# Pacing the gpsimd queue's later embedding gathers with memsets of a scratch tile

A Trainium2 kernel in raw Bass, reviewed for correctness before it was run.

## The reference

~~~python
import numpy as np
import jax
import jax.numpy as jnp
def _softmax(x, axis=-1):
    return jax.nn.softmax(x, axis=axis)
def _gelu(x):
    return jax.nn.gelu(x, approximate=True)
def _silu(x):
    return jax.nn.silu(x)
def _sigmoid(x):
    return jax.nn.sigmoid(x)
def _layernorm(x, axis=-1, eps=1e-05):
    m = jnp.mean(x, axis=axis, keepdims=True)
    v = jnp.var(x, axis=axis, keepdims=True)
    return (x - m) / jnp.sqrt(v + eps)
def _scatter_add(tgt, idx, src, axis=0):
    return tgt.at[idx].add(src)
def _segment_sum(src, seg, n):
    return jax.ops.segment_sum(src, seg, n)
kernel_name = 'mk_dlrm_tower_d1_rec_r8_26dd7d'
def setup_inputs(seed: int=0):
    np.random.seed(seed)
    _w = jnp.asarray
    def _rec_inputs():
        import jax
        import jax.numpy as jnp
        _tk = jax.random.key(seed)
        ids = jnp.stack([jax.random.randint(jax.random.fold_in(_tk, 200 + f), (512,), 0, v, jnp.int32) for f, v in enumerate([1250, 1250, 12500, 1000, 1000, 1250, 125000, 1250, 1000, 1250, 1000, 1000, 1250, 12500, 1000, 1250, 12500, 1000, 12500, 1000, 1000, 12500, 12500, 12500, 1000, 1000])], axis=1)
        tbl_0 = 0.05 * jax.random.normal(jax.random.fold_in(_tk, 500 + 0), (1250, 128), jnp.float32)
        tbl_1 = 0.05 * jax.random.normal(jax.random.fold_in(_tk, 500 + 1), (1250, 128), jnp.float32)
        tbl_2 = 0.05 * jax.random.normal(jax.random.fold_in(_tk, 500 + 2), (12500, 128), jnp.float32)
        tbl_3 = 0.05 * jax.random.normal(jax.random.fold_in(_tk, 500 + 3), (1000, 128), jnp.float32)
        tbl_4 = 0.05 * jax.random.normal(jax.random.fold_in(_tk, 500 + 4), (1000, 128), jnp.float32)
        tbl_5 = 0.05 * jax.random.normal(jax.random.fold_in(_tk, 500 + 5), (1250, 128), jnp.float32)
        tbl_6 = 0.05 * jax.random.normal(jax.random.fold_in(_tk, 500 + 6), (125000, 128), jnp.float32)
        tbl_7 = 0.05 * jax.random.normal(jax.random.fold_in(_tk, 500 + 7), (1250, 128), jnp.float32)
        tbl_8 = 0.05 * jax.random.normal(jax.random.fold_in(_tk, 500 + 8), (1000, 128), jnp.float32)
        tbl_9 = 0.05 * jax.random.normal(jax.random.fold_in(_tk, 500 + 9), (1250, 128), jnp.float32)
        tbl_10 = 0.05 * jax.random.normal(jax.random.fold_in(_tk, 500 + 10), (1000, 128), jnp.float32)
        tbl_11 = 0.05 * jax.random.normal(jax.random.fold_in(_tk, 500 + 11), (1000, 128), jnp.float32)
        tbl_12 = 0.05 * jax.random.normal(jax.random.fold_in(_tk, 500 + 12), (1250, 128), jnp.float32)
        tbl_13 = 0.05 * jax.random.normal(jax.random.fold_in(_tk, 500 + 13), (12500, 128), jnp.float32)
        tbl_14 = 0.05 * jax.random.normal(jax.random.fold_in(_tk, 500 + 14), (1000, 128), jnp.float32)
        tbl_15 = 0.05 * jax.random.normal(jax.random.fold_in(_tk, 500 + 15), (1250, 128), jnp.float32)
        tbl_16 = 0.05 * jax.random.normal(jax.random.fold_in(_tk, 500 + 16), (12500, 128), jnp.float32)
        tbl_17 = 0.05 * jax.random.normal(jax.random.fold_in(_tk, 500 + 17), (1000, 128), jnp.float32)
        tbl_18 = 0.05 * jax.random.normal(jax.random.fold_in(_tk, 500 + 18), (12500, 128), jnp.float32)
        tbl_19 = 0.05 * jax.random.normal(jax.random.fold_in(_tk, 500 + 19), (1000, 128), jnp.float32)
        tbl_20 = 0.05 * jax.random.normal(jax.random.fold_in(_tk, 500 + 20), (1000, 128), jnp.float32)
        tbl_21 = 0.05 * jax.random.normal(jax.random.fold_in(_tk, 500 + 21), (12500, 128), jnp.float32)
        tbl_22 = 0.05 * jax.random.normal(jax.random.fold_in(_tk, 500 + 22), (12500, 128), jnp.float32)
        tbl_23 = 0.05 * jax.random.normal(jax.random.fold_in(_tk, 500 + 23), (12500, 128), jnp.float32)
        tbl_24 = 0.05 * jax.random.normal(jax.random.fold_in(_tk, 500 + 24), (1000, 128), jnp.float32)
        tbl_25 = 0.05 * jax.random.normal(jax.random.fold_in(_tk, 500 + 25), (1000, 128), jnp.float32)
        _rk = jax.random.fold_in(_tk, 7)
        r_dense_features = -0.000520686 + 1.00062 * jax.random.normal(jax.random.fold_in(_rk, 101), (512, 128), jnp.float32)
        W_top1 = 0.0405887 * jax.random.normal(jax.random.fold_in(_tk, 801), (607, 512), jnp.float32)
        W_top2 = 0.0441942 * jax.random.normal(jax.random.fold_in(_tk, 802), (512, 256), jnp.float32)
        W_top3 = 0.0625 * jax.random.normal(jax.random.fold_in(_tk, 803), (256, 1), jnp.float32)
        b_top1 = jnp.zeros((512,), jnp.float32)
        b_top2 = jnp.zeros((256,), jnp.float32)
        return (r_dense_features, ids, tbl_0, tbl_1, tbl_2, tbl_3, tbl_4, tbl_5, tbl_6, tbl_7, tbl_8, tbl_9, tbl_10, tbl_11, tbl_12, tbl_13, tbl_14, tbl_15, tbl_16, tbl_17, tbl_18, tbl_19, tbl_20, tbl_21, tbl_22, tbl_23, tbl_24, tbl_25, W_top1, b_top1, W_top2, b_top2, W_top3)
    r_dense_features, ids, tbl_0, tbl_1, tbl_2, tbl_3, tbl_4, tbl_5, tbl_6, tbl_7, tbl_8, tbl_9, tbl_10, tbl_11, tbl_12, tbl_13, tbl_14, tbl_15, tbl_16, tbl_17, tbl_18, tbl_19, tbl_20, tbl_21, tbl_22, tbl_23, tbl_24, tbl_25, W_top1, b_top1, W_top2, b_top2, W_top3 = _rec_inputs()
    def _L0_rec_setup():
        import jax, jax.numpy as jnp
        import numpy as np
        F = 26
        N = F + 1
        _TRIU_I, _TRIU_J = np.triu_indices(N, k=1)
        key = jax.random.key(seed)
        k1, k2 = jax.random.split(key)
        B, D = (2048, 128)
        dense_features = jax.random.normal(k1, (B, D), dtype=jnp.float32)
        sparse_features = jax.random.normal(k2, (B, F, D), dtype=jnp.float32)
        return {'dense_features': dense_features, 'sparse_features': sparse_features}
    _L0_rec_all = _L0_rec_setup()
    _L0_rec_in = {k: v for k, v in _L0_rec_all.items() if k in ()}
    del _L0_rec_all
    return {'r_dense_features': r_dense_features, 'ids': ids, 'tbl_0': tbl_0, 'tbl_1': tbl_1, 'tbl_2': tbl_2, 'tbl_3': tbl_3, 'tbl_4': tbl_4, 'tbl_5': tbl_5, 'tbl_6': tbl_6, 'tbl_7': tbl_7, 'tbl_8': tbl_8, 'tbl_9': tbl_9, 'tbl_10': tbl_10, 'tbl_11': tbl_11, 'tbl_12': tbl_12, 'tbl_13': tbl_13, 'tbl_14': tbl_14, 'tbl_15': tbl_15, 'tbl_16': tbl_16, 'tbl_17': tbl_17, 'tbl_18': tbl_18, 'tbl_19': tbl_19, 'tbl_20': tbl_20, 'tbl_21': tbl_21, 'tbl_22': tbl_22, 'tbl_23': tbl_23, 'tbl_24': tbl_24, 'tbl_25': tbl_25, 'W_top1': W_top1, 'b_top1': b_top1, 'W_top2': W_top2, 'b_top2': b_top2, 'W_top3': W_top3}
def reference(r_dense_features, ids, tbl_0, tbl_1, tbl_2, tbl_3, tbl_4, tbl_5, tbl_6, tbl_7, tbl_8, tbl_9, tbl_10, tbl_11, tbl_12, tbl_13, tbl_14, tbl_15, tbl_16, tbl_17, tbl_18, tbl_19, tbl_20, tbl_21, tbl_22, tbl_23, tbl_24, tbl_25, W_top1, b_top1, W_top2, b_top2, W_top3):
    import jax
    import jax.numpy as jnp
    def _L0_rec_ref(dense_features, sparse_features):
        import jax, jax.numpy as jnp
        import numpy as np
        F = 26
        N = F + 1
        _TRIU_I, _TRIU_J = np.triu_indices(N, k=1)
        combined = jnp.concatenate([dense_features[:, None, :], sparse_features], axis=1)
        interactions = jnp.einsum('bnd,bmd->bnm', combined, combined)
        interactions_flat = interactions[:, _TRIU_I, _TRIU_J]
        return jnp.concatenate([dense_features, interactions_flat], axis=1)
    e = jnp.stack([tbl_0[ids[:, 0]], tbl_1[ids[:, 1]], tbl_2[ids[:, 2]], tbl_3[ids[:, 3]], tbl_4[ids[:, 4]], tbl_5[ids[:, 5]], tbl_6[ids[:, 6]], tbl_7[ids[:, 7]], tbl_8[ids[:, 8]], tbl_9[ids[:, 9]], tbl_10[ids[:, 10]], tbl_11[ids[:, 11]], tbl_12[ids[:, 12]], tbl_13[ids[:, 13]], tbl_14[ids[:, 14]], tbl_15[ids[:, 15]], tbl_16[ids[:, 16]], tbl_17[ids[:, 17]], tbl_18[ids[:, 18]], tbl_19[ids[:, 19]], tbl_20[ids[:, 20]], tbl_21[ids[:, 21]], tbl_22[ids[:, 22]], tbl_23[ids[:, 23]], tbl_24[ids[:, 24]], tbl_25[ids[:, 25]]], axis=1)
    z = _L0_rec_ref(r_dense_features, e)
    z = z.reshape(z.shape[0], -1)
    h = jnp.concatenate([z, r_dense_features], axis=1)
    h = jnp.maximum(h @ W_top1 + b_top1, 0.0)
    h = jnp.maximum(h @ W_top2 + b_top2, 0.0)
    y = h @ W_top3
    return y
_drawn_inputs = setup_inputs
def setup_inputs(seed=0):
    import zlib
    import numpy as np
    out = dict(_drawn_inputs(seed))
    spreads = {'b_top1': (0.0, 0.1), 'b_top2': (0.0, 0.1)}
    factors = {}
    for name, (base, spread) in spreads.items():
        noise = np.random.default_rng([zlib.crc32(name.encode()), seed]).standard_normal(out[name].shape)
        drawn = base * np.exp(spread * noise) if base else spread * noise
        out[name] = jnp.asarray(drawn.astype(out[name].dtype))
    for name, factor in factors.items():
        out[name] = (out[name] * factor).astype(out[name].dtype)
    return out
~~~

## The kernel before

This version passed the check below.

~~~python
from contextlib import ExitStack
import numpy as np
import concourse.bass as bass
from concourse import mybir
ALU = mybir.AluOpType
ACT = mybir.ActivationFunctionType
F32 = mybir.dt.float32
F32R = mybir.dt.float32r
BF16 = mybir.dt.bfloat16
I32 = mybir.dt.int32
I16 = mybir.dt.int16
P = 128
B = 512
D = 128
F = 26
N = F + 1
NPAD = 32
RUN = 4
TILES = B // P
BANK = 512
H1, H2 = 512, 256
M1, M2 = H1 // P, H2 // P
ONEHOT_TABLES = [4, 10, 11, 19, 20, 24, 25, 3, 8, 14, 0]
VP = 125
CHUNKS = [8] * 10 + [10]
CH = max(CHUNKS)
SIZES = sorted(set(CHUNKS))
FIRST_COLUMN = {c: sum(x + 1 for x in SIZES if x < c) for c in SIZES}
ROW_COLUMNS = sum(c + 1 for c in SIZES)
BEFORE_TABLE = [sum(c - 1 for c in CHUNKS[:h]) for h in range(len(CHUNKS))]
VP_A = VP // 16 * 16
NOH = len(ONEHOT_TABLES)
TABLE_RING = 4
WORK_RING = 2
ROWS_RING = 3
GATHERED = [f for f in range(F) if f not in ONEHOT_TABLES]
SOURCES = [f + 1 for f in GATHERED]
GROUPS = [(t, SOURCES[i:i + 4]) for t in range(TILES) for i in range(0, len(SOURCES), 4)]
GROUPS[-1:] = [(TILES - 1, GROUPS[-1][1][:-1]), (TILES - 1, GROUPS[-1][1][-1:])]
AFTER_LOOKUP = [[], [], [0], [], [1], [2], [], [3], [4], [], [5]]
IN_GRAM = [6, 7]
BEFORE_GRAM = [[], [10, 11]]
AT_END = [[8, 9], [12]]
LAST = [13, 14, 15, 16]
ORDER = sum(AFTER_LOOKUP, []) + IN_GRAM
for _t in range(TILES - 2):
    ORDER += BEFORE_GRAM[_t] + AT_END[_t]
ORDER += LAST
assert ORDER == list(range(len(GROUPS)))
GROUPS_UP_TO = [sum(t <= tile for t, _ in GROUPS) for tile in range(TILES)]
WARM_UP = 14
HIGH, LOW = PARTS = range(2)
TRI = 3
TRIANGLE = []
_at = 0
for _i in range(0, N, TRI):
    TRIANGLE.append((_i, N - 1 - _i, _at))
    _at += TRI * (N - 1 - _i)
ZC = -(-_at // P)
ZUSED = _at
FIRST_COPIES = sum(at < P for _, _, at in TRIANGLE)
FIRST_ROWS = FIRST_COPIES * TRI
BY_VECTOR = len(TRIANGLE) - 2
def runs(features):
    out = []
    for slot, n in enumerate(features):
        if out and out[-1][1] + out[-1][2] == n:
            out[-1][2] += 1
        else:
            out.append([slot, n, 1])
    return out
def packed_w1(w1):
    first_row = [D + sum(N - 1 - a for a in range(i)) for i in range(N)]
    packed = np.zeros((ZC * P, H1), w1.dtype)
    for i, length, at in TRIANGLE:
        for u in range(TRI):
            left = N - 1 - (i + u)
            packed[at + u * length:at + u * length + left] = w1[first_row[i + u]:first_row[i + u] + left]
    chunks = list(packed.reshape(ZC, P, H1)) + [w1[0:D], w1[w1.shape[0] - D:]]
    return np.ascontiguousarray(np.stack(chunks, axis=1))
def build(nc, dense_by_column, ids, ids_by_table, tables, w1, w2, columns, identity, table_rows, out):
    with ExitStack() as ctx:
        def sb(name, shape, dt):
            return ctx.enter_context(nc.sbuf_tensor(name, shape, dt))
        def sem(name):
            return ctx.enter_context(nc.semaphore(name))
        ident_sb = sb("ident_sb", [P, P], F32)
        row_id = sb("row_id", [P, ROW_COLUMNS], F32)
        distance = sb("distance", [VP, B], F32)
        ident = ident_sb[:, :]
        zeros = sb("zeros", [P, BANK], BF16)
        ids_sb = sb("ids_sb", [P, TILES, F], I32)
        dense_sb = sb("dense_sb", [D, B], F32)
        rows_sb = sb("rows_sb", [P, ROWS_RING, len(GATHERED), D], F32)
        xt = sb("xt", [P, B // RUN, N, RUN], F32)
        table_sb = sb("table_sb", [VP, TABLE_RING, CH * D], F32)
        parts_sb = [sb(f"part{i}_sb", [VP, WORK_RING, CH * D], F32R) for i in PARTS]
        idrow = sb("idrow", [P, TABLE_RING, B], I16)
        onehot = sb("onehot", [VP, WORK_RING, CH, B], F32R)
        zz = sb("zz", [P, N + 1, NPAD], F32)
        z = sb("z", [P, ZC * P], F32)
        zt = sb("zt", [P, 2, ZC, P], F32)
        h1 = sb("h1", [P, 2, M1, P], F32)
        h2 = sb("h2", [P, TILES, M2, P], F32)
        w1_sb = sb("w1_sb", [P, ZC + 2, H1], F32)
        w1d = sb("w1d", [P, H1], F32)
        w2_sb = sb("w2_sb", [P, M1, H2], F32)
        columns_sb = sb("columns_sb", [P, M1 + 2 * M2], F32)
        b1_sb = columns_sb[:, 0:M1]
        b2_sb = columns_sb[:, M1:M1 + M2]
        w3_sb = columns_sb[:, M1 + M2:M1 + 2 * M2]
        y_sb = sb("y_sb", [P, P], F32)
        def bank(name, banks=1):
            return ctx.enter_context(nc.psum_tensor(name, [P, banks, BANK], F32))
        ps_a = bank("ps_a", 2)
        ps_rows = bank("ps_rows", 2)
        ps_gram = bank("ps_gram", 2)
        ps_z = bank("ps_z")
        ps_h2 = bank("ps_h2")
        SPB = NPAD // 2
        ids_landed = sem("ids_landed")
        ident_landed = sem("ident_landed")
        row_id_landed = sem("row_id_landed")
        dense_landed = sem("dense_landed")
        w1_landed = sem("w1_landed")
        layers_landed = sem("layers_landed")
        idrow_landed = [sem(f"idrow_landed{i}") for i in range(TABLE_RING)]
        table_landed = [sem(f"table_landed{i}") for i in range(TABLE_RING)]
        group_landed = [sem(f"group_landed{g}") for g in range(len(GROUPS))]
        zeros_ready = sem("zeros_ready")
        gram_zeroed = sem("gram_zeroed")
        w1d_summed = sem("w1d_summed")
        onehot_ready = sem("onehot_ready")
        last_onehot_ready = sem("last_onehot_ready")
        dense_copied = sem("dense_copied")
        distance_ready = sem("distance_ready")
        part_ready = [sem(f"part{i}_ready") for i in PARTS]
        lookup_done = sem("lookup_done")
        lookup_copied = sem("lookup_copied")
        group_turned = sem("group_turned")
        group_copied = sem("group_copied")
        gram_done = sem("gram_done")
        blocks_turned = sem("blocks_turned")
        first_chunk_packed = sem("first_chunk_packed")
        triangle_packed = sem("triangle_packed")
        z_turned = sem("z_turned")
        z_copied = sem("z_copied")
        h1_done = sem("h1_done")
        h1_low_ready = sem("h1_low_ready")
        h1_high_ready = sem("h1_high_ready")
        h2_done = sem("h2_done")
        h2_ready = sem("h2_ready")
        y_done = sem("y_done")
        y_copied = sem("y_copied")
        stored = sem("stored")
        def diagonal(i, length):
            flat, step = zz[:, :, :].rearrange("p m n -> p (m n)"), NPAD + 1
            first = i * step + 1
            return flat[:, first:first + TRI * step].rearrange("p (r l) -> p r l", r=TRI)[:, :, 0:length]
        def z_bank(t, c):
            return ps_rows[:, 0, :] if t == TILES - 1 and c == 0 else ps_z[:, 0, :]
        def h2_block(t, m):
            return ps_rows[:, 1, 0:P] if t == TILES - 1 and m == M2 - 1 else ps_h2[:, 0, m * P:(m + 1) * P]
        def y_row(t):
            return ps_h2[NPAD * t:NPAD * t + 1, 0, H2:H2 + P]
        block = ctx.enter_context(nc.Block())
        @block.sync
        def _(sp):
            def load_table(h):
                s, f = h % TABLE_RING, ONEHOT_TABLES[h]
                if h >= TABLE_RING:
                    sp.wait_ge(lookup_done, h - TABLE_RING + 1)
                sp.dma_start(idrow[:, s, :], ids_by_table[h:h + 1, :].to_broadcast([P, B])).then_inc(idrow_landed[s], 16)
                n = CHUNKS[h] * D
                rows = tables[f].rearrange("(p c) d -> p (c d)", c=CHUNKS[h])
                sp.dma_start(table_sb[0:VP_A, s, 0:n], rows[0:VP_A, :]).then_inc(table_landed[s], 16)
                sp.dma_start(table_sb[VP_A:VP, s, 0:n], rows[VP_A:VP, :]).then_inc(table_landed[s], 16)
            sp.dma_start(ids_sb[:, :, :], ids).then_inc(ids_landed, 16)
            for h in range(NOH):
                load_table(h)
            sp.dma_start(w1_sb[:, :, :], w1).then_inc(w1_landed, 16)
            sp.dma_start(w2_sb[:, :, :], w2).then_inc(layers_landed, 16)
            sp.dma_start(columns_sb[:, :], columns).then_inc(layers_landed, 16)
            sp.wait_ge(y_copied, TILES)
            sp.dma_start(out.rearrange("(t p) o -> t (o p)", p=P), y_sb[0:P:NPAD, :]).then_inc(stored, 16)
            sp.wait_ge(stored, 16)
        @block.gpsimd
        def _(pool):
            pool.wait_ge(ids_landed, 16)
            for g, (t, features) in enumerate(GROUPS):
                if t >= ROWS_RING and t != GROUPS[g - 1][0]:
                    pool.wait_ge(group_turned, GROUPS_UP_TO[t - ROWS_RING])
                for n in features:
                    f = n - 1
                    pool.indirect_dma_start(
                        rows_sb[:, t % ROWS_RING, GATHERED.index(f), :], None, tables[f],
                        bass.IndirectOffsetOnAxis(ids_sb[:, t, f:f + 1], 0),
                    ).then_inc(group_landed[g], 16)
        @block.tensor
        def _(pe):
            def lookup(h):
                w, chunks = h % WORK_RING, CHUNKS[h]
                if h >= 2:
                    pe.wait_ge(lookup_copied, h - 1)
                for part in PARTS:
                    pe.wait_ge(part_ready[part], h + 1)
                    for c in range(chunks):
                        if part == HIGH and c < chunks - 1:
                            pe.wait_ge(onehot_ready, BEFORE_TABLE[h] + c + 1)
                        elif part == HIGH:
                            pe.wait_ge(last_onehot_ready, h + 1)
                        last = pe.matmul(ps_a[:, h % 2, :], parts_sb[part][:, w, c * D:(c + 1) * D],
                                         onehot[:, w, c, :], start=(part == HIGH and c == 0),
                                         stop=(part == LOW and c == chunks - 1))
                last.then_inc(lookup_done, 1)
            def turn_group(g):
                t, features = GROUPS[g]
                if g >= 2:
                    pe.wait_ge(group_copied, g - 1)
                if g == 0:
                    pe.wait_ge(ident_landed, 16)
                pe.wait_ge(group_landed[g], 16 * len(features))
                for slot, n in enumerate(features):
                    last = pe.transpose(ps_rows[:, g % 2, slot * P:(slot + 1) * P],
                                        rows_sb[:, t % ROWS_RING, GATHERED.index(n - 1), :], ident)
                last.then_inc(group_turned, 1)
            def gram(t, half):
                if half == 0:
                    pe.wait_ge(group_copied, GROUPS_UP_TO[t])
                    pe.wait_ge(lookup_copied, NOH)
                    if t == 0:
                        pe.wait_ge(dense_copied, 1)
                        pe.wait_ge(gram_zeroed, 1)
                    else:
                        pe.wait_ge(blocks_turned, t)
                for s in range(SPB):
                    for j in range(P // NPAD):
                        b = t * P + j * NPAD + half * SPB + s
                        x = xt[:, b // RUN, :, b % RUN]
                        last = pe.matmul(ps_gram[j * NPAD:j * NPAD + N, half, s * N:(s + 1) * N], x, x,
                                         start=True, stop=True)
                if half == 1:
                    last.then_inc(gram_done, 1)
            def turn_z(t, chunks):
                if t < TILES - 1:
                    pe.wait_ge(triangle_packed, t + 1)
                elif 0 in chunks:
                    pe.wait_ge(first_chunk_packed, 1)
                else:
                    pe.wait_ge(triangle_packed, t + 2)
                if t:
                    pe.wait_ge(z_copied, t)
                for c in chunks:
                    last = pe.transpose(z_bank(t, c)[:, c * P:(c + 1) * P], z[:, c * P:(c + 1) * P], ident)
                last.then_inc(z_turned, 1)
            def layer1_dense(t):
                if t == 0:
                    pe.wait_ge(w1d_summed, 1)
                    pe.wait_ge(lookup_copied, NOH)
                else:
                    pe.wait_ge(h1_low_ready, t)
                    pe.wait_ge(h1_high_ready, t)
                for m in range(M1):
                    pe.matmul(ps_a[:, m // 2, (m % 2) * P:(m % 2 + 1) * P], w1d[:, m * P:(m + 1) * P],
                              dense_sb[:, t * P:(t + 1) * P], start=(m % 2 == 0), stop=False, skip_group_check=True)
            def layer1_pairs(t, k, chunks=range(ZC)):
                if k == 0:
                    if t == 0:
                        pe.wait_ge(w1_landed, 16)
                    pe.wait_ge(z_copied, t + 1 + (t == TILES - 1 and ZC - 1 in chunks))
                for m in range(2 * k, 2 * k + 2):
                    for c in chunks:
                        last = pe.matmul(ps_a[:, k, (m % 2) * P:(m % 2 + 1) * P], w1_sb[:, c, m * P:(m + 1) * P],
                                         zt[:, t % 2, c, :], start=False, stop=(c == ZC - 1), skip_group_check=True)
                if ZC - 1 in chunks:
                    last.then_inc(h1_done, 1)
            def layer2(t, half):
                if half == 0:
                    pe.wait_ge(layers_landed, 32)
                    if t:
                        pe.wait_ge(h2_ready, M2 * t)
                pe.wait_ge(h1_high_ready if half else h1_low_ready, t + 1)
                for k in range(half * M1 // 2, (half + 1) * M1 // 2):
                    for m in range(M2):
                        last = pe.matmul(ps_h2[:, 0, m * P:(m + 1) * P], w2_sb[:, k, m * P:(m + 1) * P], h1[:, t % 2, k, :],
                                         start=(k == 0 and m == 0), stop=(k == M1 - 1), skip_group_check=True)
                if half:
                    last.then_inc(h2_done, 1)
            def layer2_last():
                t = TILES - 1
                pe.wait_ge(y_copied, t)
                for half, ready in enumerate((h1_low_ready, h1_high_ready)):
                    pe.wait_ge(ready, t + 1)
                    for m in range(M2):
                        for k in range(half * M1 // 2, (half + 1) * M1 // 2):
                            last = pe.matmul(h2_block(t, m), w2_sb[:, k, m * P:(m + 1) * P], h1[:, t % 2, k, :],
                                             start=(k == 0), stop=(k == M1 - 1))
                        if half:
                            last.then_inc(h2_done, 1)
            def layer3(tiles):
                for k in range(M2):
                    if tiles[-1] == TILES - 1:
                        pe.wait_ge(h2_ready, M2 * (TILES - 1) + k + 1)
                    elif k == 0:
                        pe.wait_ge(h2_ready, M2 * (tiles[-1] + 1))
                    for t in tiles:
                        last = pe.matmul(y_row(t), w3_sb[:, k:k + 1], h2[:, t, k, :],
                                         start=(k == 0), stop=(k == M2 - 1))
                last.then_inc(y_done, 1)
            pe.wait_ge(zeros_ready, 1)
            for _ in range(WARM_UP):
                pe.matmul(ps_z[:, 0, :], zeros[:, 0:P], zeros[:, :], start=True, stop=True)
            for h in range(NOH):
                lookup(h)
                for g in AFTER_LOOKUP[h]:
                    turn_group(g)
            for half in range(2):
                gram(0, half)
                turn_group(IN_GRAM[half])
            layer1_dense(0)
            turn_z(0, range(ZC))
            for k in range(2):
                layer1_pairs(0, k)
            for t in range(TILES - 2):
                for g in BEFORE_GRAM[t]:
                    turn_group(g)
                for half in range(2):
                    gram(t + 1, half)
                    layer2(t, half)
                for g in AT_END[t]:
                    turn_group(g)
                layer1_dense(t + 1)
                turn_z(t + 1, range(ZC))
                for k in range(2):
                    layer1_pairs(t + 1, k)
            t = TILES - 2
            for g in LAST[:-1]:
                turn_group(g)
            layer2(t, 0)
            turn_group(LAST[-1])
            layer2(t, 1)
            t = TILES - 1
            for half in range(2):
                gram(t, half)
            layer1_dense(t)
            turn_z(t, range(1))
            layer3(range(TILES - 1))
            layer1_pairs(t, 0, range(1))
            turn_z(t, range(1, ZC))
            layer1_pairs(t, 1, range(1))
            layer1_pairs(t, 0, range(1, ZC))
            layer1_pairs(t, 1, range(1, ZC))
            layer2_last()
            layer3([t])
        @block.vector
        def _(dve):
            dve.memset(zeros[:, :], 0.0).then_inc(zeros_ready, 1)
            dve.memset(ps_gram[:, :, 0:SPB * N], 0.0).then_inc(gram_zeroed, 1)
            dve.wait_ge(row_id_landed, 16)
            def prepare_lookup(h):
                s, w = h % TABLE_RING, h % WORK_RING
                dve.wait_ge(idrow_landed[s], 16 * (h // TABLE_RING + 1))
                if h >= WORK_RING:
                    dve.wait_ge(lookup_done, h - WORK_RING + 1)
                first, n = FIRST_COLUMN[CHUNKS[h]], CHUNKS[h] * D
                for c in range(CHUNKS[h] - 1):
                    dve.tensor_scalar(onehot[:, w, c, :], idrow[0:VP, s, :],
                                      row_id[0:VP, first + c:first + c + 1], None, ALU.is_equal).then_inc(onehot_ready, 1)
                dve.wait_ge(part_ready[HIGH], h + 1)
                dve.tensor_tensor(parts_sb[LOW][:, w, 0:n], table_sb[:, s, 0:n], parts_sb[HIGH][:, w, 0:n].bitcast(F32),
                                  ALU.subtract).then_inc(part_ready[LOW], 1)
            for h in range(NOH):
                prepare_lookup(h)
            dve.memset(z[:, ZUSED:], 0.0)
            dve.wait_ge(w1_landed, 16)
            dve.tensor_tensor(w1d[:, :], w1_sb[:, ZC, :], w1_sb[:, ZC + 1, :], ALU.add).then_inc(w1d_summed, 1)
            for t in range(TILES):
                dve.wait_ge(gram_done, t + 1)
                if t:
                    dve.wait_ge(triangle_packed, t)
                blocks = ps_gram[:, :, 0:SPB * N].rearrange("p k (s m) -> p m k s", m=N)
                if t < TILES - 1:
                    dve.transpose(zz[:, 0:N, :], blocks).then_inc(blocks_turned, 1)
                    dve.wait_ge(blocks_turned, t + 1)
                else:
                    dve.transpose(zz[:, 0:FIRST_ROWS, :], blocks[:, 0:FIRST_ROWS]).then_inc(blocks_turned, 1)
                    dve.transpose(zz[:, FIRST_ROWS:N, :], blocks[:, FIRST_ROWS:N]).then_inc(blocks_turned, 1)
                    dve.wait_ge(blocks_turned, t + 2)
                if t:
                    dve.wait_ge(z_turned, t)
                for i, length, at in TRIANGLE if t < TILES - 1 else TRIANGLE[FIRST_COPIES:BY_VECTOR]:
                    last = dve.tensor_copy(
                        z[:, at:at + TRI * length].rearrange("p (r l) -> p r l", r=TRI),
                        diagonal(i, length))
                last.then_inc(triangle_packed, 1)
                dve.wait_ge(h1_done, 2 * (t + 1))
                if t == 0:
                    dve.wait_ge(layers_landed, 32)
                if t >= 2:
                    dve.wait_ge(h2_done, t - 1)
                for m in range(M1 // 2, M1):
                    last = dve.tensor_scalar(h1[:, t % 2, m, :], ps_a[:, 1, (m % 2) * P:(m % 2 + 1) * P],
                                             b1_sb[:, m:m + 1], 0.0, ALU.add, ALU.max)
                last.then_inc(h1_high_ready, 1)
        @block.scalar
        def _(act):
            def round_table(h):
                s, w = h % TABLE_RING, h % WORK_RING
                act.wait_ge(table_landed[s], 32 * (h // TABLE_RING + 1))
                if h >= WORK_RING:
                    act.wait_ge(lookup_done, h - WORK_RING + 1)
                n = CHUNKS[h] * D
                act.copy(parts_sb[HIGH][:, w, 0:n], table_sb[:, s, 0:n]).then_inc(part_ready[HIGH], 1)
            def last_onehot(h):
                s, w = h % TABLE_RING, h % WORK_RING
                negated = FIRST_COLUMN[CHUNKS[h]] + CHUNKS[h]
                act.wait_ge(idrow_landed[s], 16 * (h // TABLE_RING + 1))
                if h:
                    act.wait_ge(last_onehot_ready, h)
                act.activation(distance[:, :], idrow[0:VP, s, :], ACT.Abs, bias=row_id[0:VP, negated:negated + 1]) \
                   .then_inc(distance_ready, 1)
                if h >= WORK_RING:
                    act.wait_ge(lookup_done, h - WORK_RING + 1)
                act.wait_ge(distance_ready, h + 1)
                act.activation(onehot[:, w, CHUNKS[h] - 1, :], distance[:, :], ACT.Relu, bias=1.0, scale=-1.0) \
                   .then_inc(last_onehot_ready, 1)
            def copy_lookup(h):
                act.wait_ge(lookup_done, h + 1)
                act.copy(xt[:, :, ONEHOT_TABLES[h] + 1, :],
                         ps_a[:, h % 2, :].rearrange("p (q r) -> p q r", r=RUN)).then_inc(lookup_copied, 1)
            def copy_group(g):
                t, features = GROUPS[g]
                act.wait_ge(group_turned, g + 1)
                for slot, n, count in runs(features):
                    last = act.copy(
                        xt[:, t * P // RUN:(t + 1) * P // RUN, n:n + count, :].rearrange("p q n r -> p n q r"),
                        ps_rows[:, g % 2, slot * P:(slot + count) * P].rearrange("p (n q r) -> p n q r", n=count, r=RUN))
                last.then_inc(group_copied, 1)
            def pack_triangle(copies, turned, packed):
                act.wait_ge(blocks_turned, turned)
                act.wait_ge(z_turned, TILES - 1)
                for i, length, at in copies:
                    last = act.copy(z[:, at:at + TRI * length].rearrange("p (r l) -> p r l", r=TRI),
                                    diagonal(i, length))
                last.then_inc(packed, 1)
            def copy_z(t, chunks=range(ZC)):
                first, count = chunks[0], len(chunks)
                act.wait_ge(z_turned, t + 1 + (first > 0))
                if t >= 2:
                    act.wait_ge(h1_done, 2 * (t - 1))
                act.copy(zt[:, t % 2, first:first + count, :],
                         z_bank(t, first)[:, first * P:(first + count) * P].rearrange("p (c b) -> p c b", c=count)) \
                   .then_inc(z_copied, 1)
            def relu1_low(t):
                act.wait_ge(h1_done, 2 * t + 1)
                if t == 0:
                    act.wait_ge(layers_landed, 32)
                if t >= 2:
                    act.wait_ge(h2_done, t - 1)
                for m in range(M1 // 2):
                    last = act.activation(h1[:, t % 2, m, :], ps_a[:, 0, m * P:(m + 1) * P], ACT.Relu, bias=b1_sb[:, m:m + 1])
                last.then_inc(h1_low_ready, 1)
            def relu2(t):
                for m in range(M2):
                    act.wait_ge(h2_done, t + 1 + (m if t == TILES - 1 else 0))
                    act.activation(h2[:, t, m, :], h2_block(t, m), ACT.Relu, bias=b2_sb[:, m:m + 1]) \
                       .then_inc(h2_ready, 1)
            def copy_y(t):
                act.wait_ge(y_done, 2 if t == TILES - 1 else 1)
                act.copy(y_sb[NPAD * t:NPAD * t + 1, :], y_row(t)).then_inc(y_copied, 1)
            act.dma_start(row_id[:, :], table_rows).then_inc(row_id_landed, 16)
            act.dma_start(dense_sb[:, :], dense_by_column).then_inc(dense_landed, 16)
            act.dma_start(ident_sb[:, :], identity).then_inc(ident_landed, 16)
            act.wait_ge(row_id_landed, 16)
            for h in range(WORK_RING):
                last_onehot(h)
                round_table(h)
            act.wait_ge(dense_landed, 16)
            act.copy(xt[:, :, 0, :], dense_sb[:, :].rearrange("p (q r) -> p q r", r=RUN)).then_inc(dense_copied, 1)
            for h in range(NOH):
                copy_lookup(h)
                if h + WORK_RING < NOH:
                    round_table(h + WORK_RING)
                    last_onehot(h + WORK_RING)
                for g in AFTER_LOOKUP[h]:
                    copy_group(g)
            for g in IN_GRAM:
                copy_group(g)
            copy_z(0)
            for t in range(TILES - 2):
                relu1_low(t)
                for g in BEFORE_GRAM[t]:
                    copy_group(g)
                relu2(t)
                for g in AT_END[t]:
                    copy_group(g)
                copy_z(t + 1)
            t = TILES - 2
            relu1_low(t)
            for g in LAST:
                copy_group(g)
            relu2(t)
            pack_triangle(TRIANGLE[:FIRST_COPIES], TILES, first_chunk_packed)
            copy_z(t + 1, range(1))
            pack_triangle(TRIANGLE[BY_VECTOR:], TILES + 1, triangle_packed)
            copy_z(t + 1, range(1, ZC))
            for t in range(TILES - 1):
                copy_y(t)
            t = TILES - 1
            relu1_low(t)
            relu2(t)
            copy_y(t)
_INPUTS = [f"tbl_{f}" for f in range(F)]
def kernel(**inputs):
    import concourse.bacc as bacc
    from concourse.bass_utils import run_bass_kernel_spmd
    nc = bacc.Bacc("TRN2", target_bir_lowering=False, num_devices=1)
    arrays = {name: np.ascontiguousarray(inputs[name]) for name in _INPUTS}
    arrays["dense_by_column"] = np.ascontiguousarray(np.asarray(inputs["r_dense_features"]).T)
    ids = np.asarray(inputs["ids"])
    arrays["ids_by_table"] = np.ascontiguousarray(ids.T[ONEHOT_TABLES].astype(np.int16))
    arrays["ids"] = np.ascontiguousarray(ids.reshape(TILES, P, F).transpose(1, 0, 2))
    arrays["w1"] = packed_w1(np.asarray(inputs["W_top1"]))
    arrays["w2"] = np.ascontiguousarray(np.asarray(inputs["W_top2"]).reshape(M1, P, H2).transpose(1, 0, 2))
    b1, b2, w3 = (np.asarray(inputs[name]) for name in ("b_top1", "b_top2", "W_top3"))
    arrays["columns"] = np.ascontiguousarray(
        np.concatenate([b1.reshape(M1, P).T, b2.reshape(M2, P).T, w3.reshape(M2, P).T], axis=1))
    arrays["identity"] = np.eye(P, dtype=np.float32)
    columns = []
    for c in SIZES:
        rows = np.arange(P * c, dtype=np.float32).reshape(P, c)
        columns += [rows, -rows[:, c - 1:]]
    arrays["table_rows"] = np.ascontiguousarray(np.concatenate(columns, axis=1))
    a = {name: nc.dram_tensor(name, x.shape, mybir.dt.from_np(x.dtype), kind="ExternalInput").ap()
         for name, x in arrays.items()}
    out = nc.dram_tensor("y", (B, 1), F32, kind="ExternalOutput").ap()
    build(nc, a["dense_by_column"], a["ids"], a["ids_by_table"], [a[f"tbl_{f}"] for f in range(F)],
          a["w1"], a["w2"], a["columns"], a["identity"], a["table_rows"], out)
    result = run_bass_kernel_spmd(nc, [arrays], core_ids=[0])
    return result.results[0]["y"]
~~~

## The change

The change spreads out the indirect gathers that the gpsimd queue issues for later tiles, so that they compete less with the one-hot table loads and early lookups. From group `PACED_FROM = 7` onward, each `indirect_dma_start` is followed by a short gpsimd memset of a scratch tile, `unread`. The memset only occupies the engine for a while before the next gather. No result depends on the scratch tile, and every semaphore and wait of the gathers stays as it was.

~~~diff
--- before.py
+++ after.py
@@ -48,8 +48,9 @@
 ORDER += LAST
 assert ORDER == list(range(len(GROUPS)))
 GROUPS_UP_TO = [sum(t <= tile for t, _ in GROUPS) for tile in range(TILES)]
 WARM_UP = 14
+PACED_FROM = 7
 HIGH, LOW = PARTS = range(2)
 TRI = 3
 TRIANGLE = []
 _at = 0
@@ -96,8 +97,9 @@
         table_sb = sb("table_sb", [VP, TABLE_RING, CH * D], F32)
         parts_sb = [sb(f"part{i}_sb", [VP, WORK_RING, CH * D], F32R) for i in PARTS]
         idrow = sb("idrow", [P, TABLE_RING, B], I16)
         onehot = sb("onehot", [VP, WORK_RING, CH, B], F32R)
+        unread = sb("unread", [P, 256], F32)
         zz = sb("zz", [P, N + 1, NPAD], F32)
         z = sb("z", [P, ZC * P], F32)
         zt = sb("zt", [P, 2, ZC, P], F32)
         h1 = sb("h1", [P, 2, M1, P], F32)
@@ -195,8 +197,10 @@
                     pool.indirect_dma_start(
                         rows_sb[:, t % ROWS_RING, GATHERED.index(f), :], None, tables[f],
                         bass.IndirectOffsetOnAxis(ids_sb[:, t, f:f + 1], 0),
                     ).then_inc(group_landed[g], 16)
+                    if g >= PACED_FROM:
+                        pool.memset(unread[:, :], 0.0)
         @block.tensor
         def _(pe):
             def lookup(h):
                 w, chunks = h % WORK_RING, CHUNKS[h]
~~~

## The check

The check is the build for the chip, then a run in the instruction-level simulator with its race detector on. The run must end, and the outputs must be finite and agree with the reference within bounds. The ways it can end:

A. it passes
B. a data race: two accesses to the same memory (SBUF, PSUM or DRAM) that nothing orders, a PSUM bank conflict among them
C. a semaphore race: a wait that different increments can meet, or an increment or clear that is not ordered with a wait and can change what the wait sees
D. deadlock or hang: instructions wait on each other for ever, whether the build finds the cycle, the simulator stops, or the run times out
E. NaN or inf turns up in an output or on the way
F. wrong values: finite, but they differ from the reference by more than the check allows
G. a read of memory that was never written or still holds another tile's data, or an access out of bounds
H. the build refuses the kernel: no space, an operand or instruction that the hardware rules do not allow, or a check of the builder such as low-precision accumulation
I. the chip stops the program with an error

## The review, before the run

The change adds one SBUF tensor, one constant and one instruction inside the gather loop, so the review covers those and what they can disturb.

**`unread`: writers, readers, order (least trusted).** The only writer is `pool.memset(unread[:, :], 0.0)`. There is no reader.

`GROUPS` has 4+4+4+3 features per tile, and the last group is split, giving 17 groups. Groups 7 to 16 hold 3 + 15 + 15 = 33 features. So 33 memsets write the same 128 x 1024 bytes.

None of them carries a `then_inc`, and nothing waits for an earlier one. Between two neighbours stands only an `indirect_dma_start`, whose `group_landed[g]` increment reports the DMA and not the memset. The one wait in the loop, `pool.wait_ge(group_turned, GROUPS_UP_TO[t - ROWS_RING])`, fires once, at t = 3. It waits for tile 0's transposes and says nothing about a memset.

Program order on gpsimd is therefore the only order between these overlapping writes. The Trainium skill's GPSIMD Engine Reference says completion does not hold back the next Pool instruction and that a core may start the next one while others still write.

Each core rewrites its own partitions with the same zeros, so the bytes cannot come out wrong. A detector that asks for a semaphore edge between start and completion would still report a write-write race.

The old code gives mixed evidence on what the detector accepts:
- The warm-up loop writes `ps_z[:, 0, :]` 14 times from the tensor engine without a wait and passed, but the tensor engine's writes land in order.
- Outside the tensor engine, no unsynchronised rewrite exists. `distance` is guarded by `act.wait_ge(last_onehot_ready, h)` against the same engine's earlier read. `zz` is guarded by `dve.wait_ge(triangle_packed, t)`, although that wait is also implied through `h1_done`.
- Reads after writes on one engine always have a wait (`distance_ready`, `blocks_turned`).

The first suspect pair is the memsets after the first two features of group 7.

**SBUF space.** The old tensors take about 203,792 bytes per partition. The largest are `xt` 55,296, `onehot` 40,960, `rows_sb` 23,040, and `table_sb` and the two parts 20,480 each. Adding 1,024 gives about 204,816, under the roughly 208 KiB (212,992) usable. It fits.

**Operand rules.** A float32 gpsimd memset into SBUF over 128 partitions is legal, and no PSUM is touched.

**Gather ring.** `rows_sb[:, t % ROWS_RING, ...]` is reused only at t = 3, after `group_turned` reaches `GROUPS_UP_TO[0]` = 4. The memset sits after the DMA and changes neither the wait nor the count.

**Semaphore counts.** `group_landed[g]` still receives 16 per feature, against `pe.wait_ge(group_landed[g], 16 * len(features))`. No semaphore gained or lost an increment.

**Deadlock.** The memsets wait on nothing, and gpsimd takes only `ids_landed` and `group_turned`. Group 0 to 3 transposes depend on gathers issued earlier, so no cycle appears. Contention with the vector engine for the shared port is delay only.

**Allocation shift.** Tensors after `unread` move by 1,024 bytes, which keeps their alignment. Each is addressed by name.

**Uninitialised reads, numerics.** `unread` is never read, and no arithmetic changed. Outputs should be the same as before.

All value, count and space questions are closed by lines of code. The order between the memsets is not: no line supplies it, only the engine's program order.

Chances: A 43%, B 51%, C 1%, D 1%, E 0.5%, F 0.5%, G 1%, H 1.5%, I 0.5%.

Forecast: B

## The result

The version failed with a data race.

~~~text
RaceCondition: Single-core race (core 0)
WRITE(unread) without proper synchronization with prior op WRITE(unread) which is Pool instruction #33, but this WRITE is only synchronized with Pool instructions through #4.
Prior Instruction I-186 :  PL Memset out=[dt.float32@unread_set:[[256, 128], [1, 256]]] mode=Const constant=0 
Current Instruction I-190 :  PL Memset out=[dt.float32@unread_set:[[256, 128], [1, 256]]] mode=Const constant=0 
~~~

## The repair

A later version passed the same check. Against the failing version:

~~~diff
--- before.py
+++ after.py
@@ -129,6 +129,7 @@
         idrow_landed = [sem(f"idrow_landed{i}") for i in range(TABLE_RING)]
         table_landed = [sem(f"table_landed{i}") for i in range(TABLE_RING)]
         group_landed = [sem(f"group_landed{g}") for g in range(len(GROUPS))]
+        unread_written = sem("unread_written")
         zeros_ready = sem("zeros_ready")
         gram_zeroed = sem("gram_zeroed")
         w1d_summed = sem("w1d_summed")
@@ -188,6 +189,7 @@
             sp.wait_ge(stored, 16)
         @block.gpsimd
         def _(pool):
+            paced = 0
             pool.wait_ge(ids_landed, 16)
             for g, (t, features) in enumerate(GROUPS):
                 if t >= ROWS_RING and t != GROUPS[g - 1][0]:
@@ -199,7 +201,10 @@
                         bass.IndirectOffsetOnAxis(ids_sb[:, t, f:f + 1], 0),
                     ).then_inc(group_landed[g], 16)
                     if g >= PACED_FROM:
-                        pool.memset(unread[:, :], 0.0)
+                        if paced:
+                            pool.wait_ge(unread_written, paced)
+                        paced += 1
+                        pool.memset(unread[:, :], 0.0).then_inc(unread_written, 1)
         @block.tensor
         def _(pe):
             def lookup(h):
~~~

## Which parts matter

Each of these was run through the same check:

- only the part of the repair at lines 132 to 132 (from `zeros_ready = sem("zeros_ready")`) of the failing version: failed with a data race, as before
- only the part of the repair at lines 191 to 191 (from `pool.wait_ge(ids_landed, 16)`) of the failing version: failed with a data race, as before
- the repair without its part at lines 202 to 202 (from `pool.memset(unread[:, :], 0.0)`) of the failing version: failed with a data race, as before

## Why

**The fault.** The change adds `pool.memset(unread[:, :], 0.0)` inside the gather loop. Every trip with `g >= PACED_FROM` writes the whole of the same tile, and the memset carries no `then_inc`. Groups 7 to 16 hold 3 + 15 + 15 = 33 features, so there are 33 full overwrites of `unread` and no semaphore that reports any of them.

**What stands between two memsets.** Between the first two memsets of group 7 there is one `indirect_dma_start`. Its `.then_inc(group_landed[g], 16)` reports the DMA, and only the tensor engine waits on it.

The loop's own wait, `pool.wait_ge(group_turned, GROUPS_UP_TO[t - ROWS_RING])`, runs only where `t >= ROWS_RING` at a tile's first group, which is group 12. Even there it reports tile 0's transposes, not a memset. Only gpsimd's program order is left, and the detector does not accept that as order between two Pool writes.

**The message.** Prior and current instruction have the same access pattern, `[[256, 128], [1, 256]]` of `unread_set`, which is all 256 columns on all 128 partitions. The tool names the prior write as Pool instruction #33 and says the new write is synchronised with Pool only "through #4".

In code order the block has one wait, 27 gathers in groups 0 to 6, the first gather of group 7 and then the first memset. That memset is the thirtieth call. It would be #33 if four counted Pool instructions precede the first gather and each gather and memset is one instruction. On the same count #4 would be the last of those four. Where the numbering starts and how many instructions a gather becomes are not shown (I-186 and I-190 are four ids apart, while neighbouring memsets are two calls apart), so this match is possible but not proved.

**The repair.** Each memset now ends in `.then_inc(unread_written, 1)`. From the second one on, `pool.wait_ge(unread_written, paced)` stands directly before it. Before memset number k + 1, `paced` equals k, and the semaphore reaches k only when k memsets have completed. With one producer and steps of one, each wait has a single meaning, and the chain covers all 33 writes. The first memset has nothing to wait for, so `if paced:` skips its wait.

This orders the writes in fact and does more than hide them from the checker. It does add a wait on gpsimd's queue after each paced gather but the first; what that costs in time is not shown.

**What the runs of parts decide.** The semaphore declaration alone fails as before, and so does `paced = 0` alone. The repair without the wait and increment at the memset also fails as before. The ordering therefore lies in the part at the memset, and the other two parts only supply names that it uses. The increment without the wait was not run as a separate case.

**Not involved.** The gathers, `group_landed`, `rows_sb`, `ids_landed`, the SBUF space and the outputs are untouched by the repair.

**Not settled.** Giving each memset its own columns would also remove the overlap, but at 256 columns each it would take 33 x 1,024 = 33,792 bytes per partition, more than the roughly 9,200 that the old tensors leave; not run. Whether the memsets pace the gathers usefully is not shown either.

## On a chip

Probably only the checker objects: every memset writes the same zeros, and no instruction in the code reads `unread`. The Trainium skill's GPSIMD Engine Reference says each core serves its own 16 partitions of every instruction and takes up the next instruction only after its share of the last, so two memsets meet only within one core and with equal bytes. With different values or a reader elsewhere, the missing order could matter; no run on a chip is shown.

## The review in hindsight

The review named the fault and chose the right letter. The deciding step was to list what stands between two memsets and to test each item: the gather's `group_landed[g]` increment "reports the DMA and not the memset", and the `group_turned` wait fires once, for tile 0's transposes. That left only program order.

It also kept two questions apart, whether the bytes can go wrong and whether the detector demands an edge. It then searched the passing version for an unsynchronised rewrite by an engine other than the tensor engine. Finding none, it did not treat the tensor engine's warm-up loop, which the detector had accepted, as proof that Pool writes would be accepted too.

One loose phrase is in the space line: "`table_sb` and the two parts 20,480 each". Each part is 2 x 1,280 x 4 = 10,240 bytes, and the pair is 20,480. The total of 203,792 is right, so the conclusion about space stands.

## What to carry to other kernels

When filler or pacing instructions are added, treat their scratch tile as a real buffer: two writes of the same bytes on gpsimd need a semaphore edge or an explicit drain between them under this detector, even if the values are equal and nobody reads them. A DMA issued between two compute instructions of one engine does not order them, because its increment reports only the DMA. The edge used in the repair has two halves: an increment on the write's completion and a wait before the next overlapping write. Declaring a semaphore or a counter alone changed nothing in the runs above.
